# A change to a kernel

A Trainium2 kernel in Tile. Each change is traced through the code before it is run; then its result is given, and at the end why.

## The inputs

From the reference program:

~~~python
kernel_name = 'mk_adj_resnorm_d2_adj_512_2eb7de'
def setup_inputs(seed: int = 0):
    np.random.seed(seed)
    _w = jnp.asarray
    def _rec_inputs():
        import jax
        import jax.numpy as jnp
        _gk = jax.random.key(seed)
        x = -0.000929 + 1 * jax.random.normal(jax.random.fold_in(_gk, 1), (32, 512, 512), jnp.float32)
        _a = jax.random.bernoulli(jax.random.fold_in(_gk, 2), 0.03125, (512, 512))
        adj = _a.astype(jnp.int32)
        return x, adj
    x, adj = _rec_inputs()
    def _L0_gnn_setup():
        import jax, jax.numpy as jnp
        import numpy as np
        B, K, DIN, DOUT = (32, 64, 512, 512)
        key = jax.random.key(seed)
        k1, k2, k3, k4 = jax.random.split(key, 4)
        x = jax.random.normal(k1, (B, K, DIN), dtype=jnp.float32)
        adj = jax.random.randint(k2, (K, K), 0, 2, dtype=jnp.int32)
        W = jax.random.normal(k3, (DOUT, 2 * DIN), dtype=jnp.float32) * 0.02
        b = jax.random.normal(k4, (DOUT,), dtype=jnp.float32) * 0.02
        return {'x': x, 'adj': adj, 'W': W, 'b': b}
    _L0_gnn_all = _L0_gnn_setup()
    _L0_gnn_in = {k: v for k, v in _L0_gnn_all.items() if k in ('W', 'b', )}
    del _L0_gnn_all
    def _L1_gnn_setup():
        import jax, jax.numpy as jnp
        import numpy as np
        D_MODEL = 512
        NUM_HEADS = 8
        D_HEAD = D_MODEL // NUM_HEADS
        B, N = (4, 2048)
        key = jax.random.key(seed)
        ks = jax.random.split(key, 10)
        s = 1.0 / np.sqrt(D_MODEL)
        inp = {'h': jax.random.normal(ks[0], (B, N, D_MODEL), dtype=jnp.float32), 'adj': jax.random.randint(ks[1], (N, N), 0, 2, dtype=jnp.int32), 'Wq': jax.random.uniform(ks[2], (D_MODEL, D_MODEL), jnp.float32, -s, s), 'bq': jax.random.uniform(ks[3], (D_MODEL,), jnp.float32, -s, s), 'Wk': jax.random.uniform(ks[4], (D_MODEL, D_MODEL), jnp.float32, -s, s), 'bk': jax.random.uniform(ks[5], (D_MODEL,), jnp.float32, -s, s), 'Wv': jax.random.uniform(ks[6], (D_MODEL, D_MODEL), jnp.float32, -s, s), 'bv': jax.random.uniform(ks[7], (D_MODEL,), jnp.float32, -s, s), 'Wo': jax.random.uniform(ks[8], (D_MODEL, D_MODEL), jnp.float32, -s, s), 'bo': jax.random.uniform(ks[9], (D_MODEL,), jnp.float32, -s, s)}
        return inp
    _L1_gnn_all = _L1_gnn_setup()
    _L1_gnn_in = {k: v for k, v in _L1_gnn_all.items() if k in ('Wq', 'bq', 'Wk', 'bk', 'Wv', 'bv', 'Wo', 'bo', )}
    del _L1_gnn_all
    return {
        "x": x,
        "adj": adj,
        "L0_gnn_W": _L0_gnn_in["W"],
        "L0_gnn_b": _L0_gnn_in["b"],
        "L1_gnn_Wq": _L1_gnn_in["Wq"],
        "L1_gnn_bq": _L1_gnn_in["bq"],
        "L1_gnn_Wk": _L1_gnn_in["Wk"],
        "L1_gnn_bk": _L1_gnn_in["bk"],
        "L1_gnn_Wv": _L1_gnn_in["Wv"],
        "L1_gnn_bv": _L1_gnn_in["bv"],
        "L1_gnn_Wo": _L1_gnn_in["Wo"],
        "L1_gnn_bo": _L1_gnn_in["bo"],
    }
~~~

## The kernel

This version passes the check below.

~~~python
from contextlib import ExitStack
from types import SimpleNamespace
import concourse.bass as bass
import concourse.tile as tile
from concourse import mybir
from concourse.masks import make_identity
from concourse._compat import with_exitstack
FT = mybir.dt.float32
FR = mybir.dt.float32r
BF = mybir.dt.bfloat16
I32 = mybir.dt.int32
AF = mybir.ActivationFunctionType
OP = mybir.AluOpType
AX = mybir.AxisListType
P = 128
H = 8
EPS = 1e-5
BIG = 1e30
SAFE = 1e18
@with_exitstack
def gnn_attention_kernel(
    ctx: ExitStack,
    tc: tile.TileContext,
    x: bass.AP,
    adj: bass.AP,
    wiT: bass.AP,
    wjT: bass.AP,
    b0: bass.AP,
    wqT: bass.AP,
    bq: bass.AP,
    wkT: bass.AP,
    bk: bass.AP,
    wvT: bass.AP,
    bv: bass.AP,
    woT: bass.AP,
    bo: bass.AP,
    out: bass.AP,
):
    nc = tc.nc
    B, N, D = x.shape
    NC = N // P
    DC = D // P
    HP = H // 2
    HD = D // H
    Q = N // 2
    QSCALE = HD ** -0.5
    assert N == 512 and D == 512 and HD == 64
    const = ctx.enter_context(tc.tile_pool(name="const", bufs=1))
    psum = ctx.enter_context(tc.tile_pool(name="psum", bufs=2, space=bass.MemoryType.PSUM))
    dram = ctx.enter_context(tc.tile_pool(name="dram", bufs=1, space=bass.MemoryType.DRAM))
    ctx.enter_context(tc.manual_schedule())
    fast = ctx.enter_context(ExitStack())
    pools = SimpleNamespace(work=fast.enter_context(tc.tile_pool(name="work", bufs=2)))
    def work(shape, name, bufs, dtype=FT):
        return pools.work.tile(shape, dtype, name=name, bufs=bufs)
    def big():
        return work([P, 4, N], "big", 6)
    def mm_tile(bank):
        return psum.tile([P, 512], FT, name="mm" + bank, bufs=1)
    def ov_tile():
        return psum.tile([P, 512], FT, name="ov", bufs=2)
    def sc_tile():
        return psum.tile([P, 2, N], FT, name="sc", bufs=2)
    def turn_tile():
        return sc_tile()[:, 0, :]
    HA, HR = {}, {}
    XT, XA, XD, AX_T, HT, MV = {}, {}, {}, {}, {}, {}
    QT, KT, V, OT = {}, {}, {}, {}
    TX, TA, TH, TO = {}, {}, {}, {}
    def rows(ap):
        return ap.rearrange("(c p) d -> p c d", p=P)
    def load_xa(b, q):
        if q == 0:
            XA[b] = work([P, DC, N], "xa", 1)
        src = x[b].rearrange("(t p) (c q f) -> q p c t f", p=32, q=4, f=32)
        nc.sync.dma_start(XA[b][32 * q:32 * q + 32].rearrange("p c (t f) -> p c t f", f=32), src[q])
    def load_x(b):
        XT[b] = work([P, NC, D], "xh", 3)
        nc.sync.dma_start(XT[b], rows(x[b]))
    def load_row(name, src):
        t = const.tile([P, D], FT, name=name)
        nc.gpsimd.dma_start(t, bass.AP(tensor=src.tensor, offset=src.offset, ap=[[0, P], [1, D]]))
        return t
    def load_col(name, src):
        t = const.tile([P, DC], FT, name=name)
        nc.gpsimd.dma_start(t, src)
        return t
    def load_w(t, src, eng):
        eng.dma_start(t, rows(src))
        return t
    adj_i = work([P, NC, N], "big", 6, I32)
    for ic in range(NC):
        nc.sync.dma_start(adj_i[:, ic, :], adj[ic * P:(ic + 1) * P, :])
    load_x(0)
    W = {}
    def load_halves(name, src, tag, eng):
        W[name] = [work([P, 2, D], tag, 3) for _ in range(2)]
        for j in range(2):
            eng.dma_start(W[name][j], rows(src)[:, 2 * j:2 * j + 2, :])
    ident = const.tile([P, P], FT, name="ident")
    make_identity(nc, ident)
    ones = const.tile([P, P], FT, name="ones")
    nc.gpsimd.memset(ones, 1.0)
    mhalf = const.tile([P, 1], FT, name="mhalf")
    nc.gpsimd.memset(mhalf, -0.5)
    load_halves("wi", wiT, "k", nc.sync)
    load_halves("wj", wjT, "oT", nc.sync)
    for name, src in (("wv", wvT), ("wq", wqT)):
        t = load_w(work([P, NC, D], "v", 2), src, nc.sync)
        W[name] = [t[:, 0:2, :], t[:, 2:4, :]]
    load_halves("wk", wkT, "q", nc.sync)
    load_x(1)
    def load_wo():
        t = work([P, NC, D], "xh", 3)
        for h in range(4):
            for g in range(2):
                nc.sync.dma_start(t[32 * h:32 * h + 32, 2 * g:2 * g + 2], woT.rearrange("(g h r d) o -> g h d r o", g=2, h=4, r=2)[g, h])
        return t
    wo = load_wo()
    W["wo"] = [wo[:, 0:2, :], wo[:, 2:4, :]]
    adj_f = big()
    for ic in range(NC):
        nc.vector.tensor_copy(adj_f[:, ic, :], adj_i[:, ic, :])
    def turned(adj_f, t, also=None):
        for jc in range(NC):
            pt = turn_tile()
            for ic in range(NC):
                nc.tensor.transpose(pt[:, ic * P:(ic + 1) * P], adj_f[:, ic, jc * P:(jc + 1) * P], ident)
            nc.scalar.copy(t[:, jc, :], pt)
            if also is not None:
                nc.vector.tensor_copy(also[:, jc, :], pt)
        return t
    told = const.tile([P, B * 4 + 1], FT, name="told")
    adjR = const.tile([P, NC, N], FR, name="adjR")
    adjT = turned(adj_f, big(), adjR)
    deg_r = const.tile([P, N], FT, name="deg_r")
    onesR = work([P, P], "rl", 1, FR)
    nc.scalar.copy(onesR, ones)
    pd = mm_tile("a")
    for jc in range(NC):
        nc.tensor.matmul(pd, onesR, adjR[:, jc, :], start=(jc == 0), stop=(jc == NC - 1))
    deg_c = const.tile([P, NC], FT, name="deg_c")
    SPLIT = {}
    def split(b, dc):
        xs = XT[b][:, :, dc * P:(dc + 1) * P]
        hi = work([P, NC, P], "xhi", 2, FR)
        lo = work([P, NC, P], "xlo", 2, FR)
        nc.scalar.copy(hi, xs)
        nc.gpsimd.tensor_sub(lo, xs, hi.bitcast(FT))
        SPLIT[b, dc] = (hi, lo)
    def ahead(b):
        split(b, 0)
        split(b, 1)
    ahead(0)
    nc.scalar.copy(deg_r, pd)
    b0_r = load_row("b0_r", b0)
    bo_r = load_row("bo_r", bo)
    bq_c = load_col("bq_c", bq)
    bk_c = load_col("bk_c", bk)
    bv_c = const.tile([P, DC], FT, name="bv_c")
    for h in range(4):
        for g in range(2):
            nc.sync.dma_start(bv_c[32 * h:32 * h + 32, 2 * g:2 * g + 2], bv.rearrange("(g h r d) -> g h d r", g=2, h=4, r=2)[g, h])
    edge = const.tile([P, NC, N], BF, name="edge")
    def graph_forms(part):
        if part == 3:
            nc.vector.reduce_sum(deg_c, adj_f, axis=AX.X)
        elif part == 0:
            nc.vector.tensor_tensor(adj_f, adjT, adjR.bitcast(FT), op=OP.not_equal)
        elif part == 1:
            nc.vector.reduce_sum(told[:, B * 4:], adj_f.rearrange("p c i -> p (c i)"), axis=AX.X)
            nc.vector.tensor_scalar(told[:, B * 4:], told[:, B * 4:], 2.0 * SAFE, None, op0=OP.mult)
        else:
            nc.vector.tensor_scalar(edge, adjT, 0.0, None, op0=OP.not_equal)
    RING = 7
    WS = {}
    def ring_tile():
        return work([P, 2, Q], "ring", RING)
    def room(name, part):
        if name == "wq" and part == 0:
            t = work([P, DC, N], "xa", 1)
            return [t[:, 0:2, :], t[:, 2:4, :]]
        if (name, part) in (("wq", 1), ("wi", 1)):
            return [work([P, 2, N], "es", 2)]
        return [work([P, 2, N], "oT" if name == "wo" else "e", 3 if name == "wo" else 4) for _ in range(2 - part)]
    def combine(name, eng, part):
        w = W[name]
        a11, a12, a21, a22 = [w[j][:, :, Q * i:Q * i + Q] for i in range(2) for j in range(2)]
        t = room(name, part)
        t = [u[:, c].rearrange("p (c i) -> p c i", c=2) for u in t for c in range(2)]
        if part == 0:
            s1, s2, s4 = t[:3]
            eng.tensor_tensor(s1, a21, a22, op=OP.add)
            eng.tensor_tensor(s2, s1, a11, op=OP.subtract)
            eng.tensor_tensor(s4, a12, s2, op=OP.subtract)
            made = ((6, s2), (5, s1), (3, s4))
            if name == "wo":
                made += ((1, a11), (2, a12))
        else:
            s3, n22 = t[:2]
            eng.tensor_tensor(s3, a11, a21, op=OP.subtract)
            eng.tensor_scalar(n22, a22, -1.0, 1.0, op0=OP.mult, op1=OP.mult)
            made = ((7, s3), (4, n22))
        for i, u in made:
            WS[name, i] = dram.tile([P, 2, Q], FT, name=f"{name}_{i}")
            nc.sync.dma_start(WS[name, i], u)
    for name, src in (("wi", wiT), ("wj", wjT), ("wv", wvT), ("wq", wqT), ("wk", wkT)):
        WS[name, 1] = rows(src)[:, 0:2, 0:Q]
        WS[name, 2] = rows(src)[:, 2:4, 0:Q]
    KEYS, TILES = [], []
    ring = SimpleNamespace(used=0)
    def prefetch():
        while len(TILES) < min(len(KEYS), ring.used + RING) and KEYS[len(TILES)] in WS:
            t = ring_tile()
            nc.sync.dma_start(t, WS[KEYS[len(TILES)]])
            TILES.append(t)
    def take(key):
        t = TILES[ring.used]
        assert KEYS[ring.used] == key
        ring.used += 1
        return t
    def ln_stats(mv, y):
        st = work([P, 6], "st", 4)
        nc.vector.bn_stats(st, y)
        nc.vector.bn_aggr(mv[:, 0:2], st)
        nc.gpsimd.tensor_scalar(mv[:, 2:3], mv[:, 1:2], EPS, 1.0, op0=OP.add, op1=OP.mult)
        nc.gpsimd.tensor_tensor(mv[:, 3:4], mv[:, 2:3], mhalf, OP.pow)
        nc.gpsimd.tensor_scalar(mv[:, 4:5], mv[:, 0:1], mv[:, 3:4], -1.0, op0=OP.mult, op1=OP.mult)
    def ln_apply(mv, y):
        nc.scalar.activation(y, y, AF.Identity, bias=mv[:, 4:5], scale=mv[:, 3:4])
    def stats(b, half):
        for ic in range(2 * half, 2 * half + 2):
            MV[b, ic] = work([P, 5], "mv", 12)
            ln_stats(MV[b, ic], XT[b][:, ic, :])
    def apply(b, half):
        for ic in range(2 * half, 2 * half + 2):
            ln_apply(MV.pop((b, ic)), XT[b][:, ic, :])
    def l0_gather(b, dc, bank, adjT=None):
        xt = XT[b]
        if dc == 0:
            if b not in XA:
                XD[b] = big()
            AX_T[b] = big()
        if b not in XA:
            pt = turn_tile()
            for jc in range(NC):
                nc.tensor.transpose(pt[:, jc * P:(jc + 1) * P], xt[:, jc, dc * P:(dc + 1) * P], ident)
            nc.vector.tensor_mul(XD[b][:, dc, :], pt, deg_r)
        pm = mm_tile(bank)
        if adjT is None:
            parts = SPLIT.pop((b, dc))
            for w in range(2):
                for jc in range(NC):
                    nc.tensor.matmul(pm, parts[w][:, jc, :], adjR[:, jc, :],
                                     start=(w == 0 and jc == 0), stop=(w == 1 and jc == NC - 1))
        else:
            for jc in range(NC):
                nc.tensor.matmul(pm, xt[:, jc, dc * P:(dc + 1) * P], adjT[:, jc, :],
                                 start=(jc == 0), stop=(jc == NC - 1))
        nc.scalar.copy(AX_T[b][:, dc, :], pm)
        if adjT is None and dc + 2 < DC:
            split(b, dc + 2)
    def l0_turn(b, dc):
        if dc == 0:
            XD[b] = big()
        nc.vector.transpose(XD[b][:, dc, :], XA[b][:, dc, :])
        nc.gpsimd.tensor_tensor(XD[b][:, dc, :], XD[b][:, dc, :], deg_r, op=OP.mult)
    def base(b, ics):
        for ic in ics:
            y = XT[b][:, ic, :]
            nc.vector.scalar_tensor_tensor(y, b0_r, deg_c[:, ic:ic + 1], y, op0=OP.mult, op1=OP.add)
    def l0_norm(b, ic):
        y = XT[b][:, ic, :]
        if ic == 0:
            HT[b] = big()
        pt = turn_tile()
        for dc in range(DC):
            nc.tensor.transpose(pt[:, dc * P:(dc + 1) * P], y[:, dc * P:(dc + 1) * P], ident)
        nc.scalar.copy(HT[b][:, :, ic * P:(ic + 1) * P], pt.rearrange("p (c i) -> p c i", c=DC))
    def h_store(b, half):
        if half == 0:
            HR[b] = dram.tile([N, D], FT, name="hd", bufs=2)
        nc.scalar.dma_start(rows(HR[b])[:, 2 * half:2 * half + 2, :], XT[b][:, 2 * half:2 * half + 2, :])
    def h_load(b, half):
        if half == 0:
            HA[b] = work([P, DC, N], "xa", 1).rearrange("p (n c) (d i) -> p n (c d) i", n=2, d=2)
        src = HR[b].rearrange("(t p) (c q f) -> q p c t f", p=32, q=4, f=32)
        for q in range(4):
            nc.sync.dma_start(HA[b][32 * q:32 * q + 32, half].rearrange("p c (t f) -> p c t f", f=32),
                              src[q][:, :, 8 * half:8 * half + 8, :])
    def h_turn(b, half):
        if half == 0:
            HT[b] = big()
        nc.vector.transpose(HT[b][:, :, Q * half:Q * half + Q], HA[b][:, half])
    def add_bo(b, half):
        for ic in range(2 * half, 2 * half + 2):
            y = XT[b][:, ic, :]
            nc.gpsimd.tensor_add(y, y, bo_r)
    def quarter(src, j, n):
        return src[:, 2 * j:2 * j + 2, Q * n:Q * n + Q]
    def ot_quarter(b):
        return lambda j, n: OT[b, j][:, :, Q * n:Q * n + Q]
    def combos(T, b, quarters, which, part=None):
        if b not in T:
            T[b] = big().rearrange("p t (c i) -> p t c i", c=2)
        c = slice(0, Q) if part is None else slice(part * P, part * P + P)
        t1, t2, t3, t4 = [T[b][:, i, :, c] for i in range(4)]
        b11, b12, b21, b22 = [quarters(j, n)[:, :, c] for j in range(2) for n in range(2)]
        for i in which:
            dst, p, q = {1: (t1, b12, b11), 2: (t2, b22, t1), 3: (t3, b22, b12), 4: (t4, t2, b21)}[i]
            nc.gpsimd.tensor_tensor(dst, p, q, op=OP.subtract)
    GROUP = {1: "X", 2: "X", 6: "Y", 7: "Y", 4: "Y", 5: "Z", 3: "Z"}
    OPEN = {}
    NAMES = {"l0": ("wi", "wj"), "pj": ("wo",), "v": ("wv",), "q": ("wq",), "k": ("wk",)}
    def sources(kind, b):
        if kind == "l0":
            return [(lambda j, n: quarter(XD[b], j, n), TX[b] if b in TX else None),
                    (lambda j, n: quarter(AX_T[b], j, n), TA[b] if b in TA else None)]
        if kind == "pj":
            return [(ot_quarter(b), TO[b] if b in TO else None)]
        return [(lambda j, n: quarter(HT[b], j, n), TH[b] if b in TH else None)]
    def piece(kind, b, i, bank):
        g = GROUP[i]
        first = (kind, b, g) not in OPEN
        if first:
            OPEN[kind, b, g] = mm_tile(bank)
        pm = OPEN[kind, b, g]
        terms = []
        for name, (quarters, T) in zip(NAMES[kind], sources(kind, b)):
            a = {1: (0, 0), 2: (1, 0), 3: (1, 1)}.get(i)
            terms.append((take((name, i)), quarters(*a) if a else T[:, {5: 0, 6: 1, 7: 2, 4: 3}[i]]))
        for c in range(2):
            for n, (w, t) in enumerate(terms):
                for kc in range(2):
                    cut = slice(c * P, (c + 1) * P)
                    lhs, rhs = (w[:, kc, cut], t[:, kc, :]) if kind in "qk" else (t[:, kc, cut], w[:, kc, :])
                    nc.tensor.matmul(pm[:, c * Q:(c + 1) * Q], lhs, rhs, start=first,
                                     stop=(kc == 1 and n == len(terms) - 1), skip_group_check=True)
                    first = False
        prefetch()
        pm = pm.rearrange("p (c i) -> p c i", c=2)
        if i == 1:
            p1 = OPEN[kind, b, "p1"] = work([P, 2, Q], "p1", 3)
            nc.scalar.copy(p1, pm)
        p1 = OPEN[kind, b, "p1"]
        f, n = {1: (0, 0), 2: (0, 0), 6: (0, 1), 3: (0, 1), 4: (1, 0), 7: (1, 1), 5: (1, 1)}[i]
        if kind in ("l0", "pj"):
            y = XT[b]
            if i == 1:
                for n, f in ((1, 0), (1, 1), (0, 1)):
                    d = quarter(y, n, f)
                    nc.gpsimd.tensor_tensor(d, d, p1, op=OP.add)
            else:
                d = quarter(y, n, f)
                nc.vector.tensor_tensor(d, d, pm, op=OP.add)
        else:
            new = (kind, b, f, n) not in OPEN
            OPEN[kind, b, f, n] = True
            if kind == "v":
                if i == 1:
                    V[b] = work([P, NC, D], "v", 2)
                d = quarter(V[b], n, f)
                if i == 2:
                    nc.scalar.copy(d, pm)
                elif i != 1:
                    nc.vector.tensor_tensor(d, pm, p1 if new else d, op=OP.add)
                return
            T, bias = (QT, bq_c) if kind == "q" else (KT, bk_c)
            if i == 1:
                return
            if (b, f) not in T:
                T[b, f] = work([P, 2, N], kind, 3)
            d = T[b, f][:, :, Q * n:Q * n + Q]
            if i != 2 and not new:
                nc.vector.tensor_tensor(d, pm, d, op=OP.add)
                return
            for c in range(2):
                bc = bias[:, 2 * f + c:2 * f + c + 1]
                if i == 2:
                    nc.scalar.activation(d[:, c], pm[:, c, :], AF.Identity, bias=bc, scale=1.0)
                else:
                    nc.vector.scalar_tensor_tensor(d[:, c], pm[:, c, :], bc, p1[:, c, :], op0=OP.add, op1=OP.add)
    SC, E, ES, PV, RL = {}, {}, {}, {}, {}
    def scores(b, hp, kc):
        ps = sc_tile()
        for s in range(2):
            r = slice(s * HD, (s + 1) * HD)
            nc.tensor.matmul(ps[:, s, :], KT[b, hp // 2][r, hp % 2, kc * P:(kc + 1) * P],
                             QT[b, hp // 2][r, hp % 2, :], start=True, stop=True)
        SC[hp] = ps
        nc.scalar.activation(ps, ps, AF.Exp, scale=QSCALE)
    def mask(hp, kc):
        ps = SC.pop(hp)
        e = E[hp % 2, kc] = work([P, 2, N], "e", 4)
        nc.vector.tensor_tensor(e, ps, edge[:, kc:kc + 1, :].to_broadcast([P, 2, N]), op=OP.mult)
    def presum(i, kc):
        if kc == 1:
            ES[i] = work([P, 2, N], "es", 2)
            nc.gpsimd.tensor_add(ES[i], E[i, 0], E[i, 1])
        else:
            nc.vector.tensor_add(ES[i], ES[i], E[i, kc])
    def values(b, g, kc):
        if kc == 0:
            PV[g] = [ov_tile(), ov_tile()]
        for r in range(2):
            for h in range(4):
                c0 = (4 * g + h) * HD + 32 * r
                nc.tensor.matmul(PV[g][r][32 * h:32 * h + 32, :], V[b][:, kc, c0:c0 + 32], E[h // 2, kc][:, h % 2, :],
                                 start=(kc == 0), stop=(kc == NC - 1))
    def sums(g, kcs=(1,), last=1):
        if g not in RL:
            RL[g] = (sc_tile()[:, 0, :], work([P, N], "rl", 1))
        for kc in kcs:
            for h in range(4):
                src = ES[h // 2] if kc == 1 else E[h // 2, kc]
                nc.tensor.matmul(RL[g][0][32 * h:32 * h + 32, :], ones[:, :32], src[:, h % 2, :], start=(kc == 1), stop=(kc == last))
    def drain(b, g):
        j = 2 * (b * 2 + g)
        nc.scalar.activation(RL[g][1], RL[g][0], AF.Identity, accum_out=told[:, j:j + 1])
    def invert(g, part):
        c = slice(part * P, (part + 1) * P)
        nc.vector.reciprocal(RL[g][1][:, c], RL[g][1][:, c])
    def tell(b, g):
        j = 2 * (b * 2 + g) + 1
        nc.vector.reduce_sum(told[:, j:j + 1], RL.pop(g)[1], axis=AX.X)
    def scale(b, g, r, c=slice(0, N)):
        if (b, g) not in OT:
            OT[b, g] = work([P, 2, N], "oT", 3)
        nc.vector.tensor_mul(OT[b, g][:, r, c], PV[g][r][:, c], RL[g][1][:, c])
    def rest(b, g):
        return [(invert, g, c) for c in range(4)] + [(scale, b, g, 0), (scale, b, g, 1), (tell, b, g)]
    def store(b):
        nc.sync.dma_start(rows(out[b]), XT.pop(b))
    STEPS = 2 * HP
    PC, TR, GA = 1.73, 0.44, 1.9
    FLUSH = (0.0, None)
    def z(f, *a):
        return (0.0, f, *a)
    def pc(kind, b, i, bank):
        return (2 * PC if kind == "l0" else PC, piece, kind, b, i, bank)
    ORDER = (1, 2, 6, 7, 4, 5, 3)
    LATE = (5, 3, 6, 7, 4)
    def banks(n):
        return ("a", "b") if n % 2 == 0 else ("b", "a")
    def phase_a(n):
        A, K = banks(n)
        if n == B:
            return [pc("k", n - 1, i, bank) for i, bank in ((5, A), (6, K), (3, A))]
        xq, aq = lambda j, m: quarter(XD[n], j, m), lambda j, m: quarter(AX_T[n], j, m)
        g = [(GA, l0_gather, n, dc, A) for dc in range(DC)]
        k = [pc("k", n - 1, i, K) for i in LATE]
        res = []
        for i in range(DC):
            res += g[i:i + 1] + k[i:i + 1] + [z(l0_turn, n, i)]
            res += [z(base, n, ((), (0,), (1,), (2, 3))[i])]
            if i == 1:
                res += [z(combos, TX, n, xq, (1,)), z(combos, TA, n, aq, (1,))]
        return res + [z(combos, TX, n, xq, (2,)), z(combos, TA, n, aq, (2,)),
                      z(combos, TX, n, xq, (3, 4)), z(combos, TA, n, aq, (3, 4)),
                      pc("l0", n, 1, A), k[4]]
    def first():
        g = [(TR + GA, l0_gather, 0, dc, "b") for dc in range(DC)]
        half = lambda name, i: z(combine, name, nc.gpsimd if name in ("wi", "wj") else nc.vector, i)
        y = [(8 * PC / 4, plain, ic) for ic in range(NC)]
        n = [(TR, l0_norm, 0, ic) for ic in range(NC)]
        return [g[0], z(graph_forms, 3), g[1], g[2], half("wv", 0), g[3], z(base, 0, range(2)), z(base, 0, range(2, 4)), half("wv", 1),
                y[0], z(scaled, 0), half("wq", 0), half("wi", 0), y[1], z(scaled, 1), half("wq", 1), half("wi", 1), z(fold, 0), y[2], half("wk", 0), half("wj", 0),
                z(scaled, 2), n[0], y[3], half("wk", 1), half("wj", 1), n[1], (2 * PC, fold, 1), z(scaled, 3)]
    def plain(ic):
        pm = mm_tile("ab"[ic % 2])
        c = slice(ic * P, (ic + 1) * P)
        for j, (t, w) in enumerate(((XD[0], W["wi"]), (AX_T[0], W["wj"]))):
            for dc in range(DC):
                nc.tensor.matmul(pm, t[:, dc, c], w[dc // 2][:, dc % 2, :], start=(j + dc == 0), stop=(j == 1 and dc == DC - 1))
        y = XT[0][:, ic, :]
        nc.vector.tensor_add(y, y, pm)
        MV[0, ic] = work([P, 5], "mv", 12)
        ln_stats(MV[0, ic], y)
    def scaled(ic):
        ln_apply(MV.pop((0, ic)), XT[0][:, ic, :])
    def project(m, i):
        res = [pc("pj", m, i, banks(m)[1])]
        if i == 1:
            res = [z(combos, TO, m, ot_quarter(m), (1,))] + res
        if i == 2:
            res = [FLUSH] + res + [z(combos, TO, m, ot_quarter(m), (2, 3, 4))]
        return res
    def phase_b(n):
        m = n - 2
        if m < 0:
            res = []
            side = [z(add_bo, 0, i) for i in range(2)]
            A, K = banks(n)
            for i, bank in ((2, A), (6, K), (5, A), (7, K), (4, K), (3, A)):
                res.append(pc("l0", n, i, bank))
                if i == 4:
                    res += [z(stats, n, 0)]
                if i in (2, 6):
                    res += [z(combine, "wo", nc.vector, int(i == 6))]
                res += side[:1]
                side = side[1:]
            return res + [z(apply, n, 0), z(stats, n, 1), (TR, l0_norm, n, 0), (TR, l0_norm, n, 1)]
        A = banks(n)[0]
        l0 = {i: pc("l0", n, i, A) for i in ORDER}
        return [l0[2], *project(m, 1), l0[6], *project(m, 2), l0[7], z(add_bo, n - 1, 0), *project(m, 6), l0[4], z(stats, n, 0),
                *project(m, 7), z(between, apply, n, 0), z(between, h_store, n, 0), z(h_load, n, 0), l0[5], z(add_bo, n - 1, 1), *project(m, 4),
                z(h_turn, n, 0), l0[3], z(stats, n, 1), *project(m, 5)]
    def phase_c(n):
        m = n - 2
        norm = [(TR, l0_norm, n, ic) for ic in range(NC)]
        h = lambda j, i: quarter(HT[n], j, i)
        A, K = banks(n)
        v, q, k = [{i: pc(kind, n, i, bank) for i in ORDER} for kind, bank in (("v", A), ("q", K), ("k", A))]
        if m < 0:
            res = [v[1]] + ([z(apply, n, 1)] if n else []) + [q[1], v[2], norm[2], norm[3], z(combos, TH, n, h, (1, 2)), k[1],
                                                             z(combos, TH, n, h, (3, 4)), q[2], k[2]]
        else:
            res = [v[1], *project(m, 3), z(apply, n, 1), z(h_store, n, 1), z(stats, m, 0), v[2], z(stats, m, 1),
                   q[1], z(h_load, n, 1), k[1], z(apply, m, 0), q[2], z(between, h_turn, n, 1), z(apply, m, 1), z(store, m),
                   z(combos, TH, n, h, (1, 2)), z(combos, TH, n, h, (3, 4)), k[2]]
        side = []
        if n == 0:
            side = [z(graph_forms, 2), None, z(graph_forms, 0), None, z(graph_forms, 1)]
        for i in LATE:
            for f in q[i], v[i]:
                res += [f] + [g for g in side[:1] if g]
                side = side[1:]
                if i in (6, 7) and n < B - 1:
                    res += [z(load_xa, n + 1, 2 * (i == 7) + (f is v[i]))]
            if i == 3 and 0 < n < B - 1:
                res += [z(load_x, n + 1)]
            if i == 7 and n + 1 < B:
                res += [z(ahead, n + 1)]
        return res
    def fold(part):
        if part == 0:
            bv_w = OPEN["fold"] = work([P, DC, P], "rl", 1)
            for dc in range(DC):
                nc.vector.tensor_scalar(bv_w[:, dc, :], ones, bv_c[:, dc:dc + 1], None, op0=OP.mult)
        else:
            pd = ov_tile()
            for dc in range(DC):
                nc.tensor.matmul(pd, OPEN["fold"][:, dc, :], W["wo"][dc // 2][:, dc % 2, :], start=(dc == 0), stop=(dc == DC - 1))
            nc.vector.tensor_add(bo_r, bo_r, pd)
    def by_steps(todo, half=None):
        total, done, at, res = sum(f[0] for f in todo), 0.0, 0, []
        half = total / 2 if half is None else half
        for step in range(STEPS):
            res.append([])
            upto = half * (step + 1) / 4 if step < 4 else half + (total - half) * (step - 3) / 4
            while at < len(todo) and (done < upto - 1e-6 or step == STEPS - 1):
                res[-1].append(todo[at])
                done += todo[at][0]
                at += 1
        return res
    def last_steps():
        m = B - 2
        A, K = banks(B)
        p = {i: pc("pj", m, i, K if i in (6, 7, 4) else A) for i in ORDER}
        c = [z(combos, TO, m, ot_quarter(m), (1, 2)), z(combos, TO, m, ot_quarter(m), (3, 4))]
        own = [(4 * GA, last_part, c, 0) for c in range(2)]
        k = [pc("k", B - 1, i, K) for i in (7, 4)]
        return [[z(last_load), k[0], FLUSH, c[0], p[1], c[1], k[1]], [p[2], p[6]], [p[5], p[7], z(add_bo, B - 1, 0), z(add_bo, B - 1, 1)],
                [p[3]], [p[4]], [own[0], z(stats, m, 0), z(stats, m, 1)], [own[1], z(apply, m, 0), z(apply, m, 1), z(store, m)], []]
    def run(f):
        f[1](*f[2:])
    def between(f, *a):
        f(*a)
    ACC = {}
    def last_load():
        t = load_wo()
        W["wo"] = [t[:, 0:2, :], t[:, 2:4, :]]
    def last_part(c, half=None, ic=None):
        if c == 0:
            if half == 0:
                ACC[0], ACC[1] = mm_tile("a"), mm_tile("b")
            else:
                ACC[ic] = sc_tile()[:, 0, :]
        for ic in (range(2 * half, 2 * half + 2) if ic is None else (ic,)):
            if c == 0:
                nc.tensor.matmul(ACC[ic], ident, XT[B - 1][:, ic, :], start=True, stop=False)
            nc.tensor.matmul(ACC[ic], OT[B - 1, c // 2][:, c % 2, ic * P:(ic + 1) * P], W["wo"][c // 2][:, c % 2, :],
                             start=False, stop=(c == 3))
    def last_rows(ic):
        y = XT[B - 1][:, ic, :]
        mv = work([P, 5], "mv", 12)
        ln_stats(mv, ACC[ic])
        nc.scalar.activation(y, ACC[ic], AF.Identity, bias=mv[:, 4:5], scale=mv[:, 3:4])
        nc.sync.dma_start(rows(out[B - 1])[:, ic, :], y)
    def flags():
        nc.vector.reduce_sum(tot, told, axis=AX.X)
        pd = ov_tile()
        nc.tensor.matmul(pd[:, 0:1], ones, tot, start=True, stop=True)
        nc.vector.tensor_scalar(tot, pd[:, 0:1], SAFE, None, op0=OP.is_lt)
        nc.vector.tensor_scalar(again, tot, -1.0, 1.0, op0=OP.mult, op1=OP.add)
    PERIODS = [first() + phase_c(0) + phase_a(1)]
    half = None
    for n in range(1, B):
        todo = phase_b(n) + phase_c(n) + phase_a(n + 1)
        if n < B - 1:
            half = sum(f[0] for f in todo) / 2
        PERIODS += [by_steps(todo, half)]
    PERIODS += [last_steps()]
    for f in PERIODS[0] + [f for p in PERIODS[1:] for todo in p for f in todo]:
        if f[1] is piece:
            KEYS.extend((name, f[4]) for name in NAMES[f[2]])
    tot = const.tile([P, 1], FT, name="tot")
    again = const.tile([P, 1], I32, name="again")
    for f in PERIODS[0]:
        run(f)
        if f[1] is combine:
            prefetch()
    due = []
    for n in range(1, B + 1):
        b = n - 1
        alone = b == B - 1
        size = 1 if alone else 2
        for step in range(0, STEPS, size):
            g, kc = divmod(step, NC)
            extra = []
            for i in range(2):
                scores(b, 2 * g + i, kc)
            for f in due:
                values(*f)
            for i in range(2):
                mask(2 * g + i, kc)
            todo = [f for todo in PERIODS[n][step:step + size] for f in todo]
            while todo and todo[0][1] is between:
                run(todo.pop(0))
            if due and due[-1][2] == NC - 1:
                pb, pg = due[-1][:2]
                sums(pg, *(((1, 3), 3) if pb == B - 1 else ()))
                drain(pb, pg)
                extra = rest(pb, pg)
            due = [(b, g, kc + i) for i in range(size)]
            late = [(presum, i, c) for _, _, c in due if c > 0 for i in range(2)]
            if alone:
                if kc > 2 - g:
                    late = []
            else:
                for i in range(2):
                    scores(b, 2 * g + i, kc + 1)
                for f in late if kc > 0 else []:
                    if f[2] == kc:
                        f[0](*f[1:])
                late = [(mask, 2 * g + i, kc + 1) for i in range(2)] + extra[-1:] + [f for f in late if f[2] > kc]
                for f in extra[:-1] if extra else late[:1]:
                    f[0](*f[1:])
                late, extra = late[0 if extra else 1:], []
            for f in todo:
                if f is FLUSH:
                    some = len(extra)
                else:
                    if f[1] is l0_norm:
                        for g in late:
                            g[0](*g[1:])
                        late = []
                    run(f)
                    some = 0 if f[0] == 0.0 else len(extra) if step == 0 and alone else max(1, round(f[0] / PC))
                    if f[1] is piece and f[2] == "l0" and f[4] == 3:
                        some = 0
                if some:
                    for g in late[:1] + extra[:some]:
                        g[0](*g[1:])
                    late, extra = late[1:], extra[some:]
            for g in late + extra:
                g[0](*g[1:])
    sums(1, (1, 2), 3)
    values(B - 1, 1, 3)
    sums(1, (3,), 3)
    drain(B - 1, 1)
    for ic in range(NC):
        c = slice(ic * P, (ic + 1) * P)
        invert(1, ic)
        scale(B - 1, 1, 0, c)
        scale(B - 1, 1, 1, c)
        if ic < 2:
            last_part(0, 1, ic + 2)
            last_part(1, 1, ic + 2)
        last_part(2, ic=ic)
        last_part(3, ic=ic)
        if ic > 0:
            last_rows(ic - 1)
    tell(B - 1, 1)
    last_rows(NC - 1)
    flags()
    fast.close()
    flag = nc.values_load(again[0:1, 0:1], min_val=0, max_val=1)
    with tc.If(flag > 0), tc.tile_pool(name="general", bufs=1) as pools.work:
        wi, wj, wv, wq, wk, wo = [load_w(work([P, DC, D], f"w{i}", 1), src, nc.sync)
                                  for i, src in enumerate((wiT, wjT, wvT, wqT, wkT, woT))]
        adj_i = work([P, NC, N], "big", 6, I32)
        nc.sync.dma_start(adj_i, rows(adj))
        adj_f = big()
        nc.vector.tensor_copy(adj_f, adj_i)
        adj_t = turned(adj_f, work([P, NC, N], "adj_t", 1))
        pd = mm_tile("a")
        for jc in range(NC):
            nc.tensor.matmul(pd, ones, adj_t[:, jc, :], start=(jc == 0), stop=(jc == NC - 1))
        nc.scalar.copy(deg_r, pd)
        bias_m = work([P, NC, N], "bias_m", 1)
        nc.vector.tensor_scalar(bias_m, adj_i, 0.0, -BIG, op0=OP.is_equal, op1=OP.mult)
        any_c = work([P, NC], "any_c", 1)
        nan_c = work([P, NC], "nan_c", 1)
        nc.vector.reduce_max(any_c, bias_m, axis=AX.X)
        nc.vector.tensor_scalar(any_c, any_c, 0.0, None, op0=OP.is_equal)
        nc.vector.reciprocal(nan_c, any_c)
        nc.vector.tensor_scalar(nan_c, nan_c, 0.0, None, op0=OP.mult)
        bq_s = work([P, DC], "bq_s", 1)
        nc.vector.tensor_scalar(bq_s, bq_c, QSCALE, None, op0=OP.mult)
        def product(terms):
            pm = mm_tile("a")
            for i, (lhs, rhs) in enumerate(terms):
                nc.tensor.matmul(pm, lhs, rhs, start=(i == 0), stop=(i == len(terms) - 1))
            return pm
        with tc.For_i(0, B, 1) as b:
            g = "general"
            xt = XT[g] = work([P, NC, D], "xh", 1)
            nc.sync.dma_start(xt, x[bass.ds(b, 1)].rearrange("o (c p) d -> p (o c) d", p=P))
            for dc in range(DC):
                l0_gather(g, dc, "b", adj_t)
            base(g, range(2))
            base(g, range(2, 4))
            for ic in range(NC):
                c = slice(ic * P, (ic + 1) * P)
                pm = product([(src[:, dc, c], w[:, dc, :]) for src, w in ((XD[g], wi), (AX_T[g], wj)) for dc in range(DC)])
                nc.vector.tensor_add(xt[:, ic, :], xt[:, ic, :], pm)
            for half in range(2):
                stats(g, half)
                apply(g, half)
            for ic in range(NC):
                l0_norm(g, ic)
            for half in range(2):
                add_bo(g, half)
            V[g] = work([P, NC, D], "v", 1)
            for ic in range(NC):
                c = slice(ic * P, (ic + 1) * P)
                nc.vector.tensor_copy(V[g][:, ic, :], product([(HT[g][:, dc, c], wv[:, dc, :]) for dc in range(DC)]))
            for hp in range(HP):
                c = slice(hp * P, (hp + 1) * P)
                qt, kt = work([P, N], "q", 1), work([P, N], "k", 1)
                for t, w, bias, by in ((qt, wq, bq_s, QSCALE), (kt, wk, bk_c, 1.0)):
                    pm = product([(w[:, dc, c], HT[g][:, dc, :]) for dc in range(DC)])
                    nc.scalar.activation(t, pm, AF.Identity, bias=bias[:, hp:hp + 1], scale=by)
                OT[g, hp] = work([P, N], "oT", HP)
                for qb in range(NC):
                    ps = sc_tile()
                    pr = work([P, 2, N], "pr", 1)
                    sm = work([P, 8], "sm", 1)
                    pT = work([P, 2, NC, P], "pT", 1)
                    for s in range(2):
                        r = slice(s * HD, (s + 1) * HD)
                        nc.tensor.matmul(ps[:, s, :], qt[r, qb * P:(qb + 1) * P], kt[r, :], start=True, stop=True)
                    for s in range(2):
                        nc.vector.tensor_tensor_reduce(pr[:, s, :], ps[:, s, :], bias_m[:, qb, :], 1.0, -3.0e38,
                                                       OP.add, OP.max, sm[:, s:s + 1])
                    nc.vector.tensor_scalar(sm[:, 2:4], sm[:, 0:2], -1.0, nan_c[:, qb:qb + 1],
                                            op0=OP.mult, op1=OP.add)
                    for s in range(2):
                        nc.scalar.activation(pr[:, s, :], pr[:, s, :], AF.Exp, bias=sm[:, 2 + s:3 + s], scale=1.0,
                                             accum_out=sm[:, 4 + s:5 + s])
                    nc.vector.reciprocal(sm[:, 6:8], sm[:, 4:6])
                    for s in range(2):
                        nc.vector.tensor_scalar(pr[:, s, :], pr[:, s, :], sm[:, 6 + s:7 + s], None, op0=OP.mult)
                        pt = mm_tile("b")
                        for kc in range(NC):
                            nc.tensor.transpose(pt[:, kc * P:(kc + 1) * P], pr[:, s, kc * P:(kc + 1) * P], ident)
                        nc.vector.tensor_copy(pT[:, s].rearrange("p c i -> p (c i)"), pt)
                    pm = ov_tile()
                    for kc in range(NC):
                        for s in range(2):
                            c0 = hp * P + s * HD
                            nc.tensor.matmul(pm[s * HD:(s + 1) * HD, :P], V[g][:, kc, c0:c0 + HD], pT[:, s, kc, :],
                                             start=(kc == 0), stop=(kc == NC - 1))
                    nc.scalar.copy(OT[g, hp][:, qb * P:(qb + 1) * P], pm[:, :P])
            for ic in range(NC):
                c = slice(ic * P, (ic + 1) * P)
                pm = product([(OT[g, hp][:, c], wo[:, hp, :]) for hp in range(HP)])
                nc.vector.tensor_add(xt[:, ic, :], xt[:, ic, :], pm)
            for half in range(2):
                stats(g, half)
                apply(g, half)
            nc.sync.dma_start(out[bass.ds(b, 1)].rearrange("o (c p) d -> p (o c) d", p=P), XT.pop(g))
def kernel(**inputs):
    import numpy as _np
    import concourse.bacc as _bacc
    import concourse.tile as _tile
    from concourse import mybir as _mybir
    from concourse.bass_utils import run_bass_kernel_spmd as _run
    a = {k: _np.asarray(v) for k, v in inputs.items()}
    D = a["x"].shape[-1]
    W = a["L0_gnn_W"]
    laid = {
        "x": a["x"],
        "adj": a["adj"],
        "wiT": W[:, :D].T,
        "wjT": W[:, D:].T,
        "b0": a["L0_gnn_b"],
        "wqT": a["L1_gnn_Wq"].T,
        "bq": a["L1_gnn_bq"].reshape(-1, 128).T,
        "wkT": a["L1_gnn_Wk"].T,
        "bk": a["L1_gnn_bk"].reshape(-1, 128).T,
        "wvT": a["L1_gnn_Wv"].T,
        "bv": a["L1_gnn_bv"],
        "woT": a["L1_gnn_Wo"].T,
        "bo": a["L1_gnn_bo"],
    }
    nc = _bacc.Bacc("TRN2", target_bir_lowering=False, num_devices=1)
    arrays, args = {}, []
    for name, v in laid.items():
        v = _np.ascontiguousarray(v)
        arrays[f"in_{name}_dram"] = v
        args.append(nc.dram_tensor(f"in_{name}_dram", v.shape, _mybir.dt.from_np(v.dtype), kind="ExternalInput").ap())
    args.append(nc.dram_tensor("out_0_dram", a["x"].shape, _mybir.dt.float32, kind="ExternalOutput").ap())
    with _tile.TileContext(nc) as tc:
        gnn_attention_kernel(tc, *args)
    r = _run(nc, [arrays], core_ids=[0])
    return r.results[0]["out_0_dram"]
~~~

## The check

Each version is built for the chip and then run in the instruction-level simulator with its race detector on. The run must end, and the outputs must be finite and agree with the reference within bounds. A version can fail by a data race, a semaphore race, a deadlock, NaN or inf, wrong values, a read of memory that it has not written, or a refusal by the build. The simulator fills memory that was never written with NaN and refuses most reads of bytes that still belong to an earlier tile. Tile gives a tile its slot at its first write; tiles of one tag take their slots in the order in which the code first writes them, while other ready work may be reordered; a deadlock over slots is found when the kernel is built. The race detector takes semaphore waits and drains, with what follows from them, as order. Queue order serves between TensorE's matmuls and transposes, except in the row-tile case below; on another engine it does not order a compute instruction's write after an earlier compute instruction's read, whatever the distance. It also counts as data races, when nothing orders them, two engines on one PSUM bank and 32-partition quadrant, reads included; two matmuls from different row tiles of one tiling mode into one bank and quadrant; and two Pool instructions in which different Q7 cores both read or both write the same 16 partitions, the cores being counted from each operand's start partition. A wait on an engine's compute instruction covers its earlier compute instructions. Most reads of SBUF or PSUM bytes last written under another tensor's name are refused, padding included.

## Change 1, to the kernel above

~~~diff
--- before.py
+++ after.py
@@ -269,11 +269,11 @@
         for ic in ics:
             y = XT[b][:, ic, :]
             nc.vector.scalar_tensor_tensor(y, b0_r, deg_c[:, ic:ic + 1], y, op0=OP.mult, op1=OP.add)
-    def l0_norm(b, ic):
+    def l0_norm(b, ic, bank=None):
         y = XT[b][:, ic, :]
         if ic == 0:
             HT[b] = big()
-        pt = turn_tile()
+        pt = mm_tile(bank) if bank else turn_tile()
         for dc in range(DC):
             nc.tensor.transpose(pt[:, dc * P:(dc + 1) * P], y[:, dc * P:(dc + 1) * P], ident)
         nc.scalar.copy(HT[b][:, :, ic * P:(ic + 1) * P], pt.rearrange("p (c i) -> p c i", c=DC))
@@ -491,15 +491,13 @@
             res = []
             side = [z(add_bo, 0, i) for i in range(2)]
             A, K = banks(n)
-            for i, bank in ((2, A), (6, K), (5, A), (7, K), (4, K), (3, A)):
+            for i, bank in ((2, A), (6, K), (5, A), (7, K), (3, A), (4, K)):
                 res.append(pc("l0", n, i, bank))
-                if i == 4:
-                    res += [z(stats, n, 0)]
-                if i in (2, 6):
-                    res += [z(combine, "wo", nc.vector, int(i == 6))]
+                if i == 3:
+                    res += [z(stats, n, 1)]
                 res += side[:1]
                 side = side[1:]
-            return res + [z(apply, n, 0), z(stats, n, 1), (TR, l0_norm, n, 0), (TR, l0_norm, n, 1)]
+            return res + [z(apply, n, 1), z(stats, n, 0), z(apply, n, 0), (TR, l0_norm, n, 0, A), (TR, l0_norm, n, 1, K)]
         A = banks(n)[0]
         l0 = {i: pc("l0", n, i, A) for i in ORDER}
         return [l0[2], *project(m, 1), l0[6], *project(m, 2), l0[7], z(add_bo, n - 1, 0), *project(m, 6), l0[4], z(stats, n, 0),
@@ -507,13 +505,13 @@
                 z(h_turn, n, 0), l0[3], z(stats, n, 1), *project(m, 5)]
     def phase_c(n):
         m = n - 2
-        norm = [(TR, l0_norm, n, ic) for ic in range(NC)]
         h = lambda j, i: quarter(HT[n], j, i)
         A, K = banks(n)
+        norm = {ic: (TR, l0_norm, n, ic, None if n == 0 else K if ic == 2 else A) for ic in (2, 3)}
         v, q, k = [{i: pc(kind, n, i, bank) for i in ORDER} for kind, bank in (("v", A), ("q", K), ("k", A))]
         if m < 0:
-            res = [v[1]] + ([z(apply, n, 1)] if n else []) + [q[1], v[2], norm[2], norm[3], z(combos, TH, n, h, (1, 2)), k[1],
-                                                             z(combos, TH, n, h, (3, 4)), q[2], k[2]]
+            wo = [z(combine, "wo", nc.vector, i) for i in range(2)] if n == 1 else []
+            res = [v[1], q[1], v[2], norm[2], norm[3], z(combos, TH, n, h, (1, 2)), k[1], *wo[:1], z(combos, TH, n, h, (3, 4)), q[2], *wo[1:], k[2]]
         else:
             res = [v[1], *project(m, 3), z(apply, n, 1), z(h_store, n, 1), z(stats, m, 0), v[2], z(stats, m, 1),
                    q[1], z(h_load, n, 1), k[1], z(apply, m, 0), q[2], z(between, h_turn, n, 1), z(apply, m, 1), z(store, m),
@@ -627,6 +625,8 @@
             todo = [f for todo in PERIODS[n][step:step + size] for f in todo]
             while todo and todo[0][1] is between:
                 run(todo.pop(0))
+            if not due:
+                run(todo.pop(0))
             if due and due[-1][2] == NC - 1:
                 pb, pg = due[-1][:2]
                 sums(pg, *(((1, 3), 3) if pb == B - 1 else ()))
@@ -637,6 +637,11 @@
             if alone:
                 if kc > 2 - g:
                     late = []
+                if g == 1 and kc == 0:
+                    for f in extra[:-1]:
+                        f[0](*f[1:])
+                    extra = extra[-1:]
+                hold = False
             else:
                 for i in range(2):
                     scores(b, 2 * g + i, kc + 1)
@@ -646,19 +651,17 @@
                 late = [(mask, 2 * g + i, kc + 1) for i in range(2)] + extra[-1:] + [f for f in late if f[2] > kc]
                 for f in extra[:-1] if extra else late[:1]:
                     f[0](*f[1:])
-                late, extra = late[0 if extra else 1:], []
+                late, extra, hold = late[0 if extra else 1:], [], bool(extra) and g == 1
             for f in todo:
                 if f is FLUSH:
                     some = len(extra)
                 else:
-                    if f[1] is l0_norm:
-                        for g in late:
-                            g[0](*g[1:])
-                        late = []
                     run(f)
                     some = 0 if f[0] == 0.0 else len(extra) if step == 0 and alone else max(1, round(f[0] / PC))
                     if f[1] is piece and f[2] == "l0" and f[4] == 3:
                         some = 0
+                    if some and hold:
+                        some, hold = 0, False
                 if some:
                     for g in late[:1] + extra[:some]:
                         g[0](*g[1:])
~~~

### Trace

1. Hunks in order.
 - `l0_norm` gains `bank`; with a bank it takes `mm_tile(bank)` (tags `mma`/`mmb`, `bufs=1`, one PSUM bank each) instead of an `sc` tile.
 - `phase_b`, `m < 0` branch (only n=1): l0 pieces 3 and 4 swap; `stats`/`apply` take half 1 first; `combine("wo", ...)` leaves; the norms of ic 0 and 1 use banks A and K.
 - `phase_c`: `norm` becomes a dict for ic 2 and 3, on K and A unless n is 0; `combine("wo", ...)` arrives here for n=1; `apply(n, 1)` leaves the `m < 0` branch.
 - Main loop: with `due` empty, one todo item runs early; for the lone batch at g=1, kc=0 the extras but the last run before todo; `hold` delays one slot of side work; the flush of `late` before an `l0_norm` is removed.

2. Does the swap of pieces 3 and 4 break the statistics of n=1? The `f, n` table gives `quarter(y, n, f)`, whose first index selects the row half. Row half 1 receives p1 at `(1, 0)` and `(1, 1)`, then pieces 6 and 3 at (1,0) and 7 and 5 at (1,1). After 2, 6, 5, 7, 3 all of these are in, so `z(stats, n, 1)` after piece 3 reads complete rows. Row half 0 still needs piece 4 at (0,1); `stats(n, 0)` follows it. Each `apply` follows its own `stats`, and both precede their norms. The values hold.

3. Do the l0 groups of n=1 leave their banks free for the first two norms? `banks(1)` gives A="b", K="a". Group X (1, 2) is on b, Y (6, 7, 4) on a, Z (5, 3) on b. X opens with piece 1 in `phase_a(1)` and ends with piece 2; Z opens at 5, after that, and ends at 3. Y ends at 4. So `l0_norm(1, 0, "b")` and `l0_norm(1, 1, "a")` come after the last accessors of the earlier tiles in both banks. They cost only a wait for the evacuating vector adds.

4. The early item: at n=1, step 0, `due` is empty, so `run(todo.pop(0))` runs the first entry of `PERIODS[1][0]`, which is l0 piece 2. It is the first piece in KEYS order at that point, so `assert KEYS[ring.used] == key` holds.

5. Are the `wo` sums stored in time? The first `("wo", i)` key belongs to `project(0, 1)` in `phase_b(2)`. The combine now runs in `phase_c(1)`, before the late q, v and k pieces. `prefetch` stops while a key is missing from WS, and every later piece calls it again. `load_x(2)`, which wants an `xh` slot, comes at i=3 of LATE, after both combines, so the old `wo` tile can be released by then.

6. Now norms 2 and 3 of n=1. `phase_c(1)` has m=-1, so the list is `res = [v[1], q[1], v[2], norm[2], norm[3], ..., k[1], ..., q[2], ..., k[2]]`. The banks are v on A="b", q on K="a", k on A="b". By hand:
 - `v[1]`: `mm_tile("b")`, group X of v opens.
 - `q[1]`: `OPEN["q", 1, "X"] = mm_tile("a")`, group X of q opens.
 - `v[2]`: same v tile, group X of v ends; b will be released.
 - `norm[2]`: `K if ic == 2`, so `mm_tile("a")`.
 - `norm[3]`: `mm_tile("b")`, whose previous tile is finished.

7. Is q's X tile finished when `norm[2]` asks for bank a? `GROUP = {1: "X", 2: "X", ...}` puts pieces 1 and 2 in one group. `q[2]`, four or more entries later, finds the key in OPEN, takes `pm = OPEN[kind, b, g]` and issues matmuls with `start=first`, which is False. It then reads `pm` by `nc.scalar.activation(d[:, c], pm[:, c, :], ...)`. So the tile first written by `q[1]` has its last accessor at `q[2]`. With `bufs=1` the tag `mma` has one slot, released only after that activation.

8. The cycle: the four transposes of `l0_norm(1, 2)` are TensorE writes to a new `mma` tile and need the slot. The slot is released after `q[2]`, whose matmuls come later in TensorE's instruction order. In that order a blocked transpose also blocks the matmuls of `q[2]`. Neither can proceed.

9. Could reordering save it? `q[2]` uses `quarter(HT, 1, 0)`, columns 0 to 255, made by norms 0 and 1, so it does not depend on `norm[2]` through data; a free scheduler could in principle lift it. However, the kernel enters `tc.manual_schedule()`. The old main loop also emptied `late` (the masks that free `sc` tiles) before every `l0_norm`, a precaution needed only if written order binds. The body of `manual_schedule` is not printed; the printed evidence points to written order.

10. Is it reached with certainty? `by_steps` splits the list without reordering it, `run` executes it in order, and the extras interleaved (values, scales, masks) touch `ov`, `sc` and SBUF, never `OPEN["q", 1, "X"]`. For n=0 the norm argument is None, so `sc` is used and the clash is absent. For n≥2 `phase_c` does not use `norm`. So n=1 alone meets it, on every run.

11. Remaining places. `hold` and the moved extras only shift `invert`, `scale` and `tell` among themselves; `scale` still follows `invert`. Without the flush, norms of n=1 no longer take `sc`, so pending masks cannot block them. The `oT` slots for the moved combines are freed by their store DMAs, and `OT[0, *]` takes at most two of three.

12. Weighing: statistics, ring keys and SBUF tags close. The one fault is `norm[2]` requesting the only slot of `mma` between `q[1]` and `q[2]`. It is structural and should be met at build time as a slot deadlock. The forecast is a deadlock; the residual doubt is whether the scheduler can hoist `q[2]`.

Verdict before the run: it deadlocks (chance of passing: 6 in 100).

### Result

The version deadlocked.

~~~text
DeadlockException: Deadlock detected!
Tile mma_988 (needed by I-989, InstMatmult from kernel.py::278) is waiting for a slot of tag 'mma' (without tag= or offset=, a tile's tag is its name) of pool 'psum' (bufs=1); all of that tag's slots are held by mma_972.
Tile ring_1008 (needed by I-1009, InstDMACopy from kernel.py::215) is waiting for a slot of tag 'ring' (without tag= or offset=, a tile's tag is its name) of pool 'work' (bufs=7); all of that tag's slots are held by ring_853, ring_855, ring_880, ring_882, ring_966, ring_977, ring_985.
If the tiles on a line above must be live at the same time, raise bufs= for their tag or give some of them another tag.
  line 818, in kernel: with _tile.TileContext(nc) as tc:
~~~

## Trying a fix

Steps 6 to 8 found it: mma_988, wanted by I-989 at the transpose of `l0_norm(1, 2)`, waits for mma_972, the open tile of `q[1]`. The ring_1008 line likely follows from stalled pieces. Norm 2 needs a bank with no open group; after `v[2]` that is A.

~~~diff
--- before.py
+++ after.py
@@ -508,5 +508,5 @@
         h = lambda j, i: quarter(HT[n], j, i)
         A, K = banks(n)
-        norm = {ic: (TR, l0_norm, n, ic, None if n == 0 else K if ic == 2 else A) for ic in (2, 3)}
+        norm = {ic: (TR, l0_norm, n, ic, None if n == 0 else A) for ic in (2, 3)}
         v, q, k = [{i: pc(kind, n, i, bank) for i in ORDER} for kind, bank in (("v", A), ("q", K), ("k", A))]
         if m < 0:
~~~

Norms 2 and 3 of n=1 now take bank b in turn: v's X tile ends at `v[2]`, each norm ends with its scalar copy, and `k[1]` opens b only afterwards. The q tile keeps bank a undisturbed. The norms of `phase_b` already find both banks closed. The risk left is a hidden fault in the moved `combine("wo", ...)`, whose three `oT` tiles share slots with `OT[0, 0]`, or in the delayed side work; both close by hand. Chance of passing: 89 in 100.

The patched version passed the check.

The run confirms that this build orders and the simulator accepts it; the patched version was not run on a chip. The patch cures the fault: norm 2 no longer asks for the bank that holds q's open group. It gives up the alternation of the two norms, so the transposes of norm 3 wait for the copy of norm 2. No run tested the other hunks alone, so none of them is proven separately.

## Why change 1 failed

The deciding rule comes from the code: a tag with `bufs=1` serves one tile until that tile's last accessor, and an accumulation group split over two list entries keeps its tile through everything written between them. Before the change `turn_tile()` protected these lines: the norms took `sc` tiles, a tag with two slots that no projection group holds at that place.

On a chip. The build stops while the instructions are being ordered, so no program exists and nothing reaches a chip.

The trace in hindsight. Steps 6 to 8 decided it.

One step is false. Step 11 says "`hold` and the moved extras only shift `invert`, `scale` and `tell` among themselves". `hold` can be true only where `extra` has just been set to `[]`, so what it postpones is the first entry of `late`, a `mask` of `kc + 1`. This does not touch the fault.

Step 9 rested on the unprinted body of `manual_schedule`. The message settles that doubt: `q[2]` was not hoisted above the transpose. The trace did not foresee the second blocked tag, `ring`. The run showed no second fault, and the patched version keeps the other hunks of change 1.

To carry over. When an instruction is moved onto another tag, list which tiles hold that tag's slots at that place in the written order, open accumulation groups included. With `bufs=1` a single open group fills the tag. Find the last accessor of the tile whose slot is needed, not just its first matmul, and see that neither it nor what it waits for is queued behind the moved instruction.
